# A change to a kernel

A Trainium2 kernel in raw Bass. Each change is traced through the code before it is run; then its result is given, and at the end why.

## The inputs

From the reference program:

~~~python
kernel_name = 'mk_cond_resid_d4_seqx_r8_055f47'
~~~

The reference program's inputs, by name, type and shape:

~~~text
x: float32 [8, 128, 512]
itok_B_2_6: int32 [8]
itok_B_1_7: int32 [8]
itok_B_0_23: int32 [8]
itok_Bx16_0_63: int32 [8, 16]
itok_B_207_1644: int32 [8]
L0_cond_W_gate: float32 [1376, 512]
L0_cond_W_up: float32 [1376, 512]
L0_cond_W_down: float32 [512, 1376]
L0_cond_A_gate: float32 [1, 16, 16, 512]
L0_cond_B_gate: float32 [1, 16, 1376, 16]
L0_cond_A_up: float32 [1, 16, 16, 512]
L0_cond_B_up: float32 [1, 16, 1376, 16]
L0_cond_A_down: float32 [1, 16, 16, 1376]
L0_cond_B_down: float32 [1, 16, 512, 16]
L1_cond_weight: float32 [512, 512]
L1_cond_bias: float32 [512]
L1_cond_lora_a_weights: float32 [8, 16, 512]
L1_cond_lora_b_weights: float32 [8, 512, 16]
L1_cond_scaling_factors: float32 [8]
L2_cond_W: float32 [512, 512]
L2_cond_b: float32 [512]
L2_cond_lora_As: float32 [32, 512, 16]
L2_cond_lora_Bs: float32 [32, 16, 512]
L3_cond_Wq: float32 [4096, 512]
L3_cond_Wk: float32 [1024, 512]
L3_cond_Wv: float32 [1024, 512]
L3_cond_Wo: float32 [512, 4096]
L3_cond_q_norm_w: float32 [128]
L3_cond_k_norm_w: float32 [128]
L3_cond_k_cache: float32 [64, 32, 8, 128]
L3_cond_v_cache: float32 [64, 32, 8, 128]
~~~

## The kernel

This version passes the check below. Parts that the changes do not touch are left out, as marked.

~~~python
from collections import namedtuple
from contextlib import ExitStack
import numpy as np
import concourse.bass as bass
from concourse import mybir
F32 = mybir.dt.float32
F32R = mybir.dt.float32r
I32 = mybir.dt.int32
F16 = mybir.dt.float16
ALU = mybir.AluOpType
ACT = mybir.ActivationFunctionType
AX = mybir.AxisListType
P = 128
B, S, H = 8, 128, 512
KT = H // P
R = 16
# ... lines 17 to 20 left out
BLK = 4
NT = B * S
TB = BLK * S
D, HQ, HK = 128, 32, 8
REP = HQ // HK
PAGES, PSIZE, NPP = 64, 32, 16
L = NPP * PSIZE
LT = L // P
NK = L + S
JT = NK // P
G = 2
NPAIR = HK // G
HP = G * REP
# ... lines 34 to 39 left out
FIRST = 1
# ... lines 41 to 43 left out
NCHUNK = 3 * KT + HP
PASSES = ((0, 0), (0, 1), (1, 0))
HALF = REP // 2
LIFT = 15.0 * float(np.log(2.0))
class Count:
    def __init__(self, sem, base=0):
        self.sem, self.base, self.n = sem, base, 0
# ... lines 51 to 53 left out
    def value(self, back=0):
        return self.base + (self.n - back)
def build_program(nc, a):
# ... lines 57 to 61 left out
    with ctx:
        def sem(name):
            return ctx.enter_context(nc.semaphore(name))
        def tensor(scope, name, shape, dt=F32):
            return scope.enter_context(nc.sbuf_tensor(name, shape, dt))
        bank = [ctx.enter_context(nc.psum_tensor(f"bank{i}", [P, 512], F32)) for i in range(2)]
        wide = [ctx.enter_context(nc.psum_tensor(f"wide{i}", [P, 1024], F32)) for i in range(2)]
        tail = [ctx.enter_context(nc.psum_tensor(f"tail{i}", [P, 512], F32)) for i in range(2)]
# ... lines 70 to 219 left out
        m_free = [sem(f"tokens_copied{i}") for i in range(2)]
# ... lines 221 to 248 left out
        with nc.Block() as block:
            @block.sync
            def _(sp):
# ... lines 252 to 266 left out
                own = adapter_of(0, R)
# ... lines 268 to 287 left out
                own = adapter_of(1, 8)
# ... lines 289 to 294 left out
                own = adapter_of(2, 32)
# ... lines 296 to 343 left out
            def _(pool):
                prepare, low_weights, number_keys, split_keys, clear_bias, run_attention = attention.gpsimd(pool)
# ... lines 346 to 556 left out
            def _(act_e):
                ac = nc.scalar
# ... lines 559 to 585 left out
                def high_silu(j):
                    for c in range(2):
# ... lines 588 to 590 left out
                        ac.activation(silu[:, c, :], gate_up_place(j, c, 0), ACT.Silu).then_inc(s_si, 1)
                def high_t():
                    for c in range(2):
                        for w in range(2):
                            act_e.wait_ge(s_tm, 2 * c + w + 1)
                            ac.copy(t_hl[:, w, half(c)], tm[:, w, :]).then_inc(s_thi, 1)
                def high_rows(i, dst):
                    act_e.wait_ge(s_rraw[i], 32)
                    ac.copy(dst[:, :, 0, :], rows_raw[:, :, :]).then_inc(s_rhi, 1)
                    ac.copy(dst[4 * R:8 * R, :, 1, :], rows_raw[4 * R:8 * R, :, :]).then_inc(s_rhi, 1)
                def high_down(j):
# ... lines 602 to 606 left out
                    ac.copy(wd_hl(j)[:, 0, :], w_raw[:, wd_slot(j), :]).then_inc(s_wdhi, 1)
                def high_act(n):
# ... lines 609 to 614 left out
                    ac.copy(act_hl[:, n % 2, 0, :], act[:, j, half(c)]).then_inc(s_acthi, 1)
# ... lines 616 to 622 left out
                def high_w12(i, dst):
                    act_e.wait_ge(s_w12[i], 16)
                    act_e.wait_ge(s_d, 2 * FT if i else FT + 6)
                    ac.copy(dst[:, 0], w_raw[:, :, :]).then_inc(s_w12hi, 1)
                def high_tail(stage):
# ... lines 628 to 630 left out
                    ac.copy(th[0:4 * R, stage % 2, 0, :], tm[0:4 * R, stage % 2, :]).then_inc(s_thih, 1)
                    ac.copy(th[:, stage % 2, 1, :], tm[:, stage % 2, :]).then_inc(s_thih, 1)
                def updated(stage):
                    c = stage % 2
                    for h in range(KT):
# ... lines 636 to 638 left out
                        ac.copy(x_half(0, h, c), in_samples(xT[:, h, half(c)])).then_inc(s_xh, 1)
                act_e.wait_ge(s_wr[0], 16)
                ac.copy(wT[:, 0, 0, 0, :, :], w_gu[:, 0, 0]).then_inc(s_whi0, 1)
                high_x(0)
                act_e.wait_ge(s_wup, 16)
                ac.copy(wT[:, 0, 1, 0, :, :], w_gu[:, 0, 1]).then_inc(s_whi0, 1)
# ... lines 645 to 716 left out
                def token(i):
                    act_e.wait_ge(m_full[0], i // 2 + 1)
                    ac.copy(x_tok[:, i, :], token_place(i)).then_inc(m_free[0], 1)
# ... lines 720 to 723 left out
            def _(dve):
                step = Count(s_dve)
                v = nc.vector
                def then(ins):
                    step.inc(ins)
                    dve.wait_ge(s_dve, step.value())
                def low_x0(c):
                    for k in range(KT):
                        dve.wait_ge(s_xhi0, c * KT + k + 1)
                        v.tensor_tensor(x_half(1, k, c), in_samples(xT[:, k, half(c)]), x_half(0, k, c), ALU.subtract).then_inc(s_xlo0, 1)
                def low_gate_up(j):
                    dve.wait_ge(s_whi0, 2 * j + 2)
                    v.tensor_tensor(wT[:, j % 2, :, 1, :, :], w_gu[:, j % 2], wT[:, j % 2, :, 0, :, :], ALU.subtract).then_inc(s_wlo0, 2)
                def low_first(w):
                    dve.wait_ge(s_whi0, w + 1)
                    v.tensor_tensor(wT[:, 0, w, 1, :, :], w_gu[:, 0, w], wT[:, 0, w, 0, :, :], ALU.subtract).then_inc(s_wlo0, 1)
                def low_b(n):
# ... lines 741 to 744 left out
                    v.tensor_tensor(b_hl[i][6 * R:8 * R, q, :], b_raw[i][6 * R:8 * R, q, :],
                                    flat(act_hl[6 * R:8 * R, n % 2], "i n")[:, 0:width], ALU.subtract).then_inc(s_blo, 1)
# ... lines 747 to 753 left out
                def low_t(c, w):
                    dve.wait_ge(s_thi, 2 * c + w + 1)
                    v.tensor_tensor(t_hl[2 * R:2 * 2 * R, w, half(c)], tm[2 * R:2 * 2 * R, w, :], t_hl[2 * R:2 * 2 * R, w, half(c)],
                                    ALU.subtract).then_inc(s_tlo, 1)
# ... lines 758 to 761 left out
                def low_down(j):
                    dve.wait_ge(s_wdhi, j + 1)
                    v.tensor_tensor(wd_hl(j)[:, 1, :], w_raw[:, wd_slot(j), :], wd_hl(j)[:, 0, :], ALU.subtract).then_inc(s_wdlo, 1)
                def low_act(n):
                    c, j = divmod(n, FT)
                    dve.wait_ge(s_acthi, n + 1)
                    v.tensor_tensor(act_hl[:, n % 2, 1, :], act[:, j, half(c)], act_hl[:, n % 2, 0, :], ALU.subtract).then_inc(s_actlo, 1)
                def low_rows(i, dst):
                    dve.wait_ge(s_rhi, 2 * i + 2)
                    v.tensor_tensor(dst[0:4 * R, :, 1, :], rows_raw[0:4 * R, :, :], dst[0:4 * R, :, 0, :], ALU.subtract).then_inc(s_rlo, 1)
                def low_a12(i, dst):
                    for c in range(2):
                        dve.wait_ge(s_a12hi, 2 * i + c + 1)
                        parts = [dst[:, c, :, p * BLK * R:(p + 1) * BLK * R].rearrange("p k (s r) -> p k s r", s=BLK) for p in range(2)]
                        v.tensor_tensor(parts[1], a12_raw[i][:, c * BLK:(c + 1) * BLK].rearrange("p s k r -> p k s r"), parts[0],
                                        ALU.subtract).then_inc(s_a12lo, 1)
                def low_w12(i, dst):
                    dve.wait_ge(s_w12hi, i + 1)
                    v.tensor_tensor(dst[:, 1], w_raw[:, :, :], dst[:, 0], ALU.subtract).then_inc(s_w12lo, 1)
# ... lines 781 to 788 left out
                def low_tail(stage):
                    c = stage % 2
                    dve.wait_ge(s_thih, 2 * stage + 2)
                    v.tensor_tensor(th[4 * R:8 * R, c, 0, :], tm[0:4 * R, c, :], th[0:4 * R, c, 0, :], ALU.subtract).then_inc(s_tloh, 1)
                def update(stage, bias, quarters=range(KT)):
                    c = stage % 2
                    for h in quarters:
                        dve.wait_ge(s_grp, stage * KT + h + 1)
                        if bias is None:
                            ins = v.tensor_tensor(xT[:, h, half(c)], quarter(stage, h), xT[:, h, half(c)], ALU.add)
                        else:
                            ins = v.scalar_tensor_tensor(xT[:, h, half(c)], quarter(stage, h), bias[:, h:h + 1], xT[:, h, half(c)], ALU.add, ALU.add)
                        ins.then_inc(s_x1, 1)
                def low_x(stage):
                    c = stage % 2
                    for h in range(KT):
                        dve.wait_ge(s_xh, stage * KT + h + 1)
                        v.tensor_tensor(x_half(1, h, c), in_samples(xT[:, h, half(c)]), x_half(0, h, c), ALU.subtract).then_inc(s_xl, 1)
# ... lines 807 to 840 left out
                angle, turned = trig_out[:, 0, :, :], trig_out[:, 1, :, :]
# ... lines 842 to 846 left out
                def reduced(i, shift):
# ... lines 848 to 858 left out
                    if i:
                        v.tensor_scalar(turned[:, 0, 0:1], pos[:, 0:1], 0.0, None, ALU.mult).then_inc(s_trig, 1)
# ... lines 861 to 872 left out
                def token(i):
                    dve.wait_ge(m_full[1], i // 2 + 1)
                    v.tensor_copy(x_tok[:, i, :], token_place(i)).then_inc(m_free[1], 1)
# ... lines 876 to 899 left out
                for j in range(FT):
# ... lines 901 to 906 left out
                    if j == 4:
                        for c in range(2):
                            dve.wait_ge(s_adhi, c + 1)
                            hi, lo = (ad_hl[:, :, c, i * BLK * R:(i + 1) * BLK * R].rearrange("p j (s r) -> p j s r", s=BLK) for i in range(2))
                            v.tensor_tensor(lo, ad_raw[:, c * BLK:(c + 1) * BLK, :].rearrange("p s (j r) -> p j s r", r=R), hi,
                                            ALU.subtract).then_inc(s_adlo, 1)
# ... lines 913 to 971 left out
                def low_quarter(h):
                    dve.wait_ge(s_xh, 5 * KT + h + 1)
                    v.tensor_tensor(x_half(1, h, 1), in_samples(xT[:, h, half(1)]), x_half(0, h, 1), ALU.subtract).then_inc(s_xl, 1)
# ... lines 975 to 979 left out
def build_attention(nc, a, tensor, sem, bank, wide, tail, ident, seq_f, table, prime, ss, var, rs, nt, mx, nm, den, rden, rden_rows, q_scale,
# ... lines 981 to 995 left out
    raw0, raw = (place(o, n, [P, REP, NK]) for n, o in (("first_raw", 135168), ("raw", 45056)))
    parts0, parts = ([place(o + i * 5120, f"{n}{i}", [P, 2, HALF, NK], F16) for i in range(2)] for n, o in (("first_parts", 45056), ("parts", 135168)))
    turned0 = place(82944, "turned0", [P, 2, HALF * JT, S], F16)
    turned = [[turned0[:, 0], turned0[:, 1]], [place(o, f"turned1_{i}", [P, HALF * JT, S], F16)[:, :, :] for i, o in enumerate((183296, 205824))]]
    spread = place(135168, "spread", [P, G, REP * S])
    k_raw = place(155648, "k_raw", [P, NPP, G, PSIZE])
    xTb = place(159744, "xTb", [P, 2, KT, S], F32R)
    bias = place(168960, "bias", [P, NK])
    kT = place(172032, "kT", [P, G, NK], F32R)
    kT_low = place(177152, "kT_low", [P, G, NK], F32R)
    qk = place(182272, "qk", [P, G, D])
# ... lines 1007 to 1019 left out
    s_k = sem("cached_keys_loaded")
# ... lines 1021 to 1023 left out
    s_khi = sem("cached_keys_high_part_ready")
# ... lines 1025 to 1034 left out
    s_kc = sem("new_keys_copied")
# ... lines 1036 to 1038 left out
    s_sfull = sem("scores_full")
# ... lines 1040 to 1047 left out
    s_o = sem("values_copied")
    s_y = sem("out_share_full")
    s_yadd = sem("out_share_copied")
    s_out = sem("out_share_stored")
    s_last = sem("last_out_loaded")
    s_lastadd = sem("last_share_added")
    s_laststored = sem("last_out_stored")
    s_ohi = sem("values_high_part_copied")
    t_full = [sem(f"probs_transposed{i}") for i in range(2)]
    t_free = [sem(f"probs_copied{i}") for i in range(2)]
    s_half = sem("probs_first_part_ready")
    s_rest = sem("probs_second_part_ready")
    s_turned = [[sem(f"probs_part{i}_turned{k}") for i in range(2)] for k in range(2)]
    s_th = [sem(f"turned_probs_high_part_ready{k}") for k in range(2)]
    s_tl = sem("turned_probs_low_part_ready")
    s_seen = sem("probs_seen_by_sync")
    c_full = [sem(f"chunk_full{i}") for i in range(2)]
    c_free = [sem(f"chunk_free{i}") for i in range(2)]
    FRONT, BACK = (3, 3), (1, 0)
    NHIGH = 3
# ... lines 1068 to 1076 left out
    def chunks_done(pair, count):
        return pair * NCHUNK + count
    def uses(slot):
        return len(range(slot, NCHUNK, NRING))
# ... lines 1081 to 1084 left out
    EARLY = {"next": ((), (0, 1), (2,), (), (3,), (4,), (5,)), "out": ((), (), (12,), (), (13, 14), (15,), ()), None: ((),) * 7}
    def late(extra, h):
        if extra == "next":
# ... lines 1088 to 1095 left out
    def turns(eng, turn):
# ... lines 1097 to 1100 left out
        for pair in range(NPAIR):
# ... lines 1102 to 1107 left out
            turn(pair, B - 1, before(pair * B + B - 1), True, True, True, "next" if more else None, True, more)
# ... lines 1109 to 1112 left out
    def gpsimd(pool):
# ... lines 1114 to 1116 left out
        def prepare():
            for i, primed in enumerate((s_vs, s_pv, s_carry, c_free[0], c_free[1], t_free[0], t_free[1],
                                        s_sfree, s_o, s_yadd, s_rope, s_klo)):
                nc.gpsimd.memset(prime[:, i:i + 1], 0.0).then_inc(primed, FIRST)
            nc.gpsimd.memset(prime[:, 17:18], 0.0).then_inc(s_sfull, HP)
# ... lines 1122 to 1124 left out
        def number_keys():
            nc.gpsimd.iota(key_no[:, :], [[1, L]], base=0, channel_multiplier=0,
                           allow_small_or_imprecise_dtypes=True).then_inc(s_keyno, 1)
        def clear_bias():
            nc.gpsimd.memset(bias[:, L:NK], 0.0).then_inc(s_keyno, 1)
        CARRIES = 8
        NCARRY = CARRIES * B
# ... lines 1132 to 1144 stand in the diff
            for i in range(first, end):
                pool.wait_ge(s_whi, chunks_done(pair, i + 1))
                nc.gpsimd.tensor_tensor(weight_place(i, 1), w_ring[i % NRING][:, :], weight_place(i, 0), ALU.subtract).then_inc(s_wlo, 1)
        def share_room(u, stored):
# ... lines 1149 to 1151 left out
        def add_share(u, b, n):
            pool.wait_ge(s_yadd, u + 1 + FIRST)
            carry(n)
            nc.gpsimd.dma_start(out[bass.ds(b, 1)].rearrange("o p h -> (o p) h"), y[:, :], accum_op=ALU.add).then_inc(s_out, 16)
        def split_values(u, n, high_too):
            if high_too:
                pool.wait_ge(s_vnew, u + 1)
                pool.wait_ge(s_v, u * (16 * NPP) + 16 * NPP)
                pool.wait_ge(s_pv, u * G + FIRST)
                carry(n)
                nc.gpsimd.tensor_copy(vt[0][:, :, :], v_raw[:, :, :]).then_inc(s_vhi, 1)
                pool.wait_ge(s_vhi, u + 1)
            else:
# ... lines 1165 to 1179 stand in the diff
                pool.wait_ge(s_th[0], u + 1)
                pool.wait_ge(s_tl, u * 2 + 1)
            carry(n)
            nc.gpsimd.tensor_copy(prT[1][:, k * HALF:(k + 1) * HALF].rearrange("p h j q -> p (h j) q"), turned[k][1]).then_inc(s_tl, 1)
        def turn(pair, b, n, share, then_x, extra=None, rest_low=None, left=()):
            u = unit(pair, b)
            own = chunk_pair(pair, extra)
            first_turn = extra and share is None
            if then_x is not None:
                pool.wait_ge(s_q1, u + 1)
                carry(n)
                if first_turn:
                    pool.wait_ge(s_xs[0], 16 * BLK)
                load_x(then_x)
                n = n + 1
            if extra == "next":
                pool.wait_ge(s_rope, u * G + 1 + FIRST)
                low_weights(own, 0, 2)
            if share is not None:
                add_share(u - 2, share, n)
# ... lines 1200 to 1206 stand in the diff
            if extra == "next":
                low_weights(own, 2, 6)
            elif extra == "out" and not first_turn:
                low_weights(own, 3 * KT, 4 * KT)
            if first_turn:
                pool.wait_ge(s_grp, 6 * KT)
                clear_bias()
            share_room(u, share is not None)
            if first_turn:
# ... lines 1216 to 1218 left out
                pool.wait_ge(s_step, u * NSTEP + MASKED)
                low_weights(own, 3 * KT, 3 * KT + 2)
                for i in range(2):
                    pool.wait_ge(m_full[i], B // 2)
# ... lines 1223 to 1252 stand in the diff
            turn(0, 1, 7, None, 2, left=LEFT)
            BEGUN = 14
            with pool.Fori(0, NPAIR - 1) as pair:
                with pool.Fori(0, B - 3) as b:
                    turn(pair, b + 2, pair * NCARRY + b * CARRIES + BEGUN, b, b + 3)
                turn(pair, B - 1, pair * NCARRY + (BEGUN + CARRIES * (B - 3)), B - 3, 0, "next")
# ... lines 1259 to 1267 left out
        return prepare, low_weights, number_keys, split_keys, clear_bias, run
    def sync(sp):
        def pages_of(site, b):
            held = [sp.alloc_register(f"page{site}_{j}") for j in range(NPP)]
            sp.load(held, table[0:1, bass.ds(b, 1), :].rearrange("p b j -> p (b j)"))
            return [sp.snap(r, donate=True, min_val=0, max_val=PAGES - 1) for r in held]
        def load_keys(pair, b, pages):
            sp.wait_ge(s_klo, unit(pair, b) + FIRST)
            for j, page in enumerate(pages):
                sp.dma_start(k_raw[:, j, :, :].rearrange("p g s -> p (g s)"),
                             k_pages[bass.ds(page * NPAIR + pair, 1)].rearrange("o d n -> (o d) n")).then_inc(s_k, 16)
        def load_rope(pair, b):
            sp.wait_ge(s_rope, unit(pair, b) * G + FIRST)
            sp.dma_start(rope[:, :, :].rearrange("p i d -> p (i d)"),
                         rope_scratch[bass.ds(b, 1)].rearrange("o p n -> (o p) n")).then_inc(s_ropel, 16)
        def load_values(pair, b, pages):
            sp.wait_ge(s_vs, unit(pair, b) + FIRST)
            for j, page in enumerate(pages):
                i = j % (P // PSIZE)
                sp.dma_start(v_raw[i * PSIZE:(i + 1) * PSIZE, j // (P // PSIZE), :],
                             v_pages[bass.ds(page * NPAIR + pair, 1)].rearrange("o s n -> (o s) n")).then_inc(s_v, 16)
        def load_weights(pair, first, end):
            for i in range(first, end):
                if not isinstance(pair, int) or i >= NRING:
                    sp.wait_ge(s_wlo, room(pair, i))
                chunk = a["pair_weights"][pair * NCHUNK + i] if isinstance(pair, int) else a["pair_weights"][bass.ds(pair * NCHUNK + i, 1)].rearrange("o p n -> (o p) n")
# ... lines 1294 to 1310 stand in the diff
            load_rope(pair, b)
            turn_probs(unit(pair, b) - 1)
            load_values(pair, b, pages)
        def run():
            with sp.Fori(0, NPAIR - 1) as pair:
# ... lines 1316 to 1330 left out
                load_weights(pair + 1, 4 * KT, NCHUNK)
# ... lines 1332 to 1342 left out
    def tensor_engine(pe, rest):
        def turn(pair, b, before, front, back, share, extra, projected, ahead):
            n, u, w = unit(pair, b), unit(pair, b - 1), unit(pair, b - 2)
            full = [Count(c, before[i]) for i, c in enumerate(c_full)]
            def begin(i):
                pe.wait_ge(c_free[i], full[i].value() + FIRST)
            first_turn = isinstance(b, int) and b == 0
# ... lines 1350 to 1378 left out
            def probs_wide(g, w):
                pe.wait_ge(s_exp, u * HP + HP)
                pe.wait_ge(t_free[w], u + FIRST)
# ... lines 1382 to 1390 left out
            def values(g, w):
                pe.wait_ge(s_phi, u * 3 + w + 1)
                sums(g, (2 * w, 2 * w + 1), (0, 1), 0)
                pe.wait_ge(t_free[w], u + 1 + FIRST)
# ... lines 1395 to 1400 left out
            def score(h):
                if h < 2:
                    pe.wait_ge(t_free[h], n + FIRST)
                    pe.wait_ge(s_sfree, n * HP + FIRST)
                else:
                    pe.wait_ge(s_sfree, n * HP + (h - 1) + FIRST)
# ... lines 1407 to 1413 left out
                last.then_inc(s_sfull, 1)
# ... lines 1415 to 1430 left out
            def output(place, of, h0, m):
                g = h0 // REP
                if g:
                    pe.wait_ge(s_ohi, of * G + g + 1)
                else:
                    pe.wait_ge(s_o, of * G + 1 + FIRST)
                for o_part, w_parts in ((0, (0, 1)), (1, (0,))):
                    if g and o_part:
                        pe.wait_ge(s_o, of * G + g + 1 + FIRST)
# ... lines 1440 to 1444 left out
            if share:
                pe.wait_ge(s_wlo, chunks_done(pair, 0) if isinstance(b, int) and b < 2 else chunks_done(pair, NCHUNK))
# ... lines 1447 to 1457 left out
            if back:
                for k in range(2):
                    pe.wait_ge(s_th[k], u + 1)
                pe.wait_ge(s_vs, u + 1 + FIRST)
                pe.wait_ge(s_o, u * G + FIRST)
# ... lines 1463 to 1469 left out
            if front:
                if not back:
                    rest.fourth_quarter()
                pe.wait_ge(s_rope, n * G + 2 + FIRST)
# ... lines 1474 to 1483 left out
            if back:
                pe.wait_ge(s_yadd, u + FIRST)
# ... lines 1486 to 1491 left out
            if front:
                begin(0)
                pe.wait_ge(s_klo, n + 1 + FIRST)
                if not back:
                    for i in range(2):
                        pe.wait_ge(m_free[i], BLK // 2)
                    pe.wait_ge(s_x1, 5 * KT + 2)
                for h in range(HP):
                    if h == REP:
                        pe.wait_ge(c_free[1], rotated + FIRST)
# ... lines 1502 to 1506 left out
                if not back:
                    for i in range(2):
                        pe.wait_ge(m_free[i], B // 2)
        turns(pe, turn)
    def scalar(act):
        ac = nc.scalar
        def high_weights(pair, i):
            act.wait_ge(s_wl[i % NRING], loaded(pair, i))
            ac.copy(weight_place(i, 0), w_ring[i % NRING][:, :]).then_inc(s_whi, 1)
        def turn(pair, b, before, front, back, share, extra, projected, ahead, rest):
# ... lines 1517 to 1521 left out
            def squares(i, h0, m, first=None):
                for h in range(m):
                    head = bank[i][:, h * D:(h + 1) * D]
                    if m == G:
                        to = head
                    else:
                        to = (wide[0][:, i * H:(i + 1) * H] if back else first_squares[:, i, :])[:, h * D:(h + 1) * D]
                    last = ac.activation(to, head, ACT.Square, accum_out=ss[:, h0 + h:h0 + h + 1])
                    if h == 0 and first:
                        last.then_inc(first, 1)
                last.then_inc(c_free[i], 1)
            def high(bank_no, nth, dst, src):
                act.wait_ge(c_full[bank_no], before[bank_no] + nth)
                ac.copy(dst, src).then_inc(s_high, 1)
            def high_probs(w):
                act.wait_ge(t_full[w], u + 1)
                if not front:
                    act.wait_ge(s_ph, 1)
                ac.copy(prT[0][:, :, 2 * w:2 * w + 2, :].rearrange("p h j q -> p j h q"),
                        wide[w][:, :].rearrange("p (j h q) -> p j h q", j=2, h=REP)).then_inc(s_phi, 1)
            def high_turned(of, k, swapped):
                act.wait_ge(s_turned[k][0], of * 16 + 16)
                act.wait_ge(s_rest, of * REP + HALF * (k + 1))
                if swapped:
                    act.wait_ge(s_turned[k][1], 16)
                ac.copy(prT[0][:, k * HALF:(k + 1) * HALF].rearrange("p h j q -> p (h j) q"), turned[k][0]).then_inc(s_th[k], 1)
            def copy_values(g):
                act.wait_ge(s_norm, u * G + g + 1)
# ... lines 1550 to 1555 stand in the diff
                act.wait_ge(s_pv, n * G + FIRST)
                ac.copy(vt[0][:, :, :], v_raw[:, :, :]).then_inc(s_vhi, 1)
            def exponential(h):
                act.wait_ge(s_nm, n * HP + h + 1)
                scores = probs(h)
                ac.activation(scores, scores, ACT.Exp, bias=nm[:, h:h + 1], scale=q_scale[:, 0, head(h)],
                              accum_out=den[:, h:h + 1]).then_inc(s_exp, 1)
            def early(place):
                for i in EARLY[extra if back else None][place]:
# ... lines 1565 to 1567 left out
                    high_weights(chunk_pair(pair, extra), i)
            def store_shares():
                act.wait_ge(s_rden, u * 2 + 2)
                for i in range(P // BLOCK):
                    act.dma_start(share_scratch[:, i * BLOCK:(i + 1) * BLOCK], rden_rows[i * BLOCK:i * BLOCK + HP, :]).then_inc(s_den, 16)
            def spread_shares():
                act.wait_ge(s_den, u * (16 * P // BLOCK) + 16 * P // BLOCK)
                act.wait_ge(s_turned[0][1], u * 16 + 16)
# ... lines 1576 to 1595 stand in the diff
                squares(1, 0, REP)
                early(0)
                arrive()
                squares(0, REP + G, REP, s_q1)
                if not back:
                    act.wait_ge(s_xs[0], 16 * BLK)
                    for i in range(3 * KT, 4 * KT):
                        high_weights(pair, i)
            if back:
# ... lines 1605 to 1610 stand in the diff
                ac.copy(y[:, :], tail[1][:, :]).then_inc(s_yadd, 1)
            if back:
                spread_shares()
            early(2)
            if front:
                high(1, 2, qT[:, 0, :], bank[1][:, :])
                early(3)
                high(0, 3, kT[:, :, L:NK], bank[0][:, 0:G * S].rearrange("p (g c) -> p g c", g=G))
# ... lines 1619 to 1622 left out
            if front:
                high(1, 3, qT[:, 1, :], bank[1][:, :])
            if back:
                high_probs(1)
                act.wait_ge(c_full[0], before[0] + (4 if front else 1))
                ac.copy(prT[0][:, :, JT - 1, :], bank[0][:, :].rearrange("p (h q) -> p h q", h=REP)).then_inc(s_phi, 1)
                copy_values(0)
            early(6)
            if front and back and extra:
                high_values()
            if back and not front:
# ... lines 1634 to 1636 left out
            if front:
                for h in range(HP):
                    for i in late(extra, h):
                        high_weights(chunk_pair(pair, extra), i)
                    exponential(h)
                    if back and h == 0:
                        copy_values(1)
                    if not back and h in (1, 3):
# ... lines 1645 to 1651 stand in the diff
                act.wait_ge(s_xs[1], 16 * (BLK - 2))
        def first_rope():
            ac.copy(rope[:, :, :], rope_all[:, 0].rearrange("p i j d -> p (i j) d")).then_inc(s_ropel, 16)
        def run(rest):
            turns(act, lambda *args: turn(*args, rest))
        return high_weights, first_rope, run
    def vector(dve, rest):
        v = nc.vector
        half = D // 2
        def turn(pair, b, before, front, back, share, extra, projected, ahead):
# ... lines 1662 to 1664 left out
            def then(ins):
                at.inc(ins)
                dve.wait_ge(s_step, at.value())
# ... lines 1668 to 1675 left out
            def root_begin():
                dve.wait_ge(c_free[0], before[0] + 2 + FIRST)
                then(v.tensor_scalar(var[:, :], ss[:, :], 1.0 / D, EPS, ALU.mult, ALU.add))
                then(v.tensor_scalar(rs[:, :].bitcast(I32), var[:, :].bitcast(I32), -0.5, float(0x5F3759DF), ALU.mult, ALU.add))
            def newton(to):
# ... lines 1681 to 1683 left out
                then(v.scalar_tensor_tensor(to, t_, 1.5, y_, ALU.add, ALU.mult))
            def scales():
                v.tensor_scalar(q_scale[:, 0, :], root, SCALE, None, ALU.mult)
                then(v.tensor_scalar(q_scale[:, 1, :], root, -SCALE, None, ALU.mult))
            def rotate(h0, m0, kinds):
                for k0, m, kind, q in kinds:
                    o, s = ra[:, k0:k0 + m, :], spare[:, k0 - h0:k0 - h0 + m, :]
                    cos_w, sin_w = (rope[:, 2 * kind + i:2 * kind + i + 1, :] for i in range(2))
                    v.tensor_tensor(o, q, cos_w.to_broadcast([P, m, D]), ALU.mult)
                    v.tensor_tensor(s[:, :, 0:half], q[:, :, half:D], sin_w[:, :, 0:half].to_broadcast([P, m, half]), ALU.mult)
                    last = v.tensor_tensor(s[:, :, half:D], q[:, :, 0:half], sin_w[:, :, half:D].to_broadcast([P, m, half]), ALU.mult)
                    if k0 == 0:
                        last.then_inc(s_q0, 1)
                then(last)
                return v.tensor_tensor(ra[:, h0:h0 + m0, :], ra[:, h0:h0 + m0, :], spare[:, 0:m0, :], ALU.add)
            keys_in_psum = tail[0][:, 0:G * D].rearrange("p (h d) -> p h d", d=D)
            first_q, second_q = (bank[i][:, :].rearrange("p (h d) -> p h d", d=D) for i in (1, 0))
            def low_probs(w):
                if not front:
                    dve.wait_ge(s_pv, u * G + 1 + FIRST)
                dve.wait_ge(s_phi, u * 3 + w + 1)
                low, high_part = (t[:, :, 2 * w:2 * w + 2, :].rearrange("p h j q -> p j h q") for t in (prT[1], prT[0]))
                v.tensor_tensor(low, wide[w][:, :].rearrange("p (j h q) -> p j h q", j=2, h=REP), high_part, ALU.subtract).then_inc(t_free[w], 1)
            def low_new():
# ... lines 1708 to 1717 stand in the diff
                dve.wait_ge(s_high, n * NHIGH + nth)
                v.tensor_tensor(dst, src, high_part, ALU.subtract).then_inc(c_free[i], 1)
            def mask_max(h):
                dve.wait_ge(s_sfull, n * HP + h + 1 + HP)
                v.memset(tick[:, 0:1], 0.0)
                scores = wide[h % 2][:, :].rearrange("p (c k) -> p c k", c=2)[:, :, 0:NK // 2]
                masked = pr[h - REP][:, :] if h >= REP else (raw if back else raw0)[:, h, :]
                v.tensor_tensor_reduce(halves(masked), scores, halves(bias[:, :]), 1.0, -3.0e38, ALU.add, ALU.max,
                                       mx[:, h:h + 1]).then_inc(s_sfree, 1)
                dve.wait_ge(s_sfree, n * HP + h + 1 + FIRST)
                v.tensor_scalar(nm[:, h:h + 1], mx[:, h:h + 1], q_scale[:, 1, head(h)], LIFT, ALU.mult, ALU.add).then_inc(s_nm, 1)
            def mask_keys():
                then(v.tensor_scalar(bias[:, 0:L], key_no[:, :], seq_f[:, bass.ds(b, 1)], NEG, ALU.is_ge, ALU.mult))
            def shares():
                dve.wait_ge(s_exp, u * HP + HP)
                v.reciprocal(rden[:, 0:HP], den[:, :]).then_inc(s_rden, 1)
                dve.wait_ge(s_rden, u * 2 + 1)
                v.transpose(rden_rows[:, :], rden[:, :]).then_inc(s_rden, 1)
            def normalise(g):
                dve.wait_ge(s_pv, u * G + g + 1 + FIRST)
                dve.wait_ge(s_spread, u * 16 + 16)
                v.tensor_tensor(tail[g][:, :], tail[g][:, :], spread[:, g, :], ALU.mult).then_inc(s_norm, 1)
            def low_values(g):
                dve.wait_ge(s_ohi, u * G + g + 1)
                v.tensor_tensor(oT[:, g, 1, :], tail[g][:, :], oT[:, g, 0, :], ALU.subtract).then_inc(s_o, 1)
            if front:
# ... lines 1744 to 1750 stand in the diff
                dve.wait_ge(c_free[0], before[0] + 2 + FIRST)
                rotate(REP + G, REP, ((REP + G, REP, 0, second_q),)).then_inc(s_rope, 1)
            if front:
                root_begin()
                for to in (rs[:, :], rs[:, :], root):
                    newton(to)
# ... lines 1757 to 1759 left out
                if back:
                    rotate(REP + G, REP, ((REP + G, REP, 0, second_q),)).then_inc(s_rope, 1)
                low(1, 1, qT_low[:, 0, :], bank[1][:, :], qT[:, 0, :])
                if not back:
                    rest.update(2)
                low(2, 0, kT_low[:, :, L:NK], bank[0][:, 0:G * S].rearrange("p (g c) -> p g c", g=G), kT[:, :, L:NK])
# ... lines 1766 to 1772 left out
            if front:
                low(3, 1, qT_low[:, 1, :], bank[1][:, :], qT[:, 1, :])
            if back:
                low_probs(1)
                low_new()
                if front:
                    mask_keys()
                normalise(0)
                if not front:
# ... lines 1782 to 1787 left out
            if front:
                for h in range(HP):
# ... lines 1790 to 1793 left out
                        low_values(0)
                    if back and h == 3:
                        low_values(1)
                    if not back and h < 2:
# ... lines 1798 to 1805 stand in the diff
    return Attention(sync, gpsimd, tensor_engine, scalar, vector)
_NAMES = ["itok_B_2_6", "itok_B_1_7", "itok_B_0_23", "itok_Bx16_0_63", "itok_B_207_1644",
          "L1_cond_bias", "L1_cond_scaling_factors", "L2_cond_b",
          "L3_cond_q_norm_w",
          "L3_cond_k_norm_w"]
def laid_out(inputs):
# ... lines 1812 to 1830 left out
    for i, (first, end) in enumerate(B_TILES):
# ... lines 1832 to 1838 left out
    for pair in range(NPAIR):
        heads, group = slice(pair * HP * D, (pair + 1) * HP * D), slice(pair * G * D, (pair + 1) * G * D)
# ... lines 1841 to 1856 left out
~~~

## The check

Each version is built for the chip and then run in the instruction-level simulator with its race detector on. The run must end, and the outputs must be finite and agree with the reference within bounds. A version can fail by a data race, a semaphore race, a deadlock, NaN or inf, wrong values, a read of memory that it has not written, or a refusal by the build. The simulator fills memory that was never written with NaN and refuses most reads of bytes that still belong to an earlier tile.

## Change 1, to the kernel above

~~~diff
--- before.py
+++ after.py
@@ -1132,13 +1132,17 @@
         def carry(n):
             pool.wait_ge(s_carry, n + FIRST)
             nc.gpsimd.tensor_tensor(tick[:, 2:3], tick[:, 1:2], tick[:, 1:2], ALU.add).then_inc(s_carry, 1)
-        def split_keys(u, n):
-            pool.wait_ge(s_k, u * (16 * NPP) + 16 * NPP)
-            pool.wait_ge(s_sfull, u * HP + HP)
-            carry(n)
+        def split_keys(u, n, high_too=True):
             cached = kT[:, :, 0:L].rearrange("p g (j s) -> p j g s", s=PSIZE)
-            nc.gpsimd.tensor_copy(cached, k_raw[:, :, :, :]).then_inc(s_khi, 1)
-            pool.wait_ge(s_khi, u + 1)
+            if high_too:
+                pool.wait_ge(s_k, u * (16 * NPP) + 16 * NPP)
+                pool.wait_ge(s_sfull, u * HP + HP)
+                carry(n)
+                nc.gpsimd.tensor_copy(cached, k_raw[:, :, :, :]).then_inc(s_khi, 1)
+                pool.wait_ge(s_khi, u + 1)
+            else:
+                pool.wait_ge(s_khi, u + 1)
+                carry(n)
             nc.gpsimd.tensor_tensor(kT_low[:, :, 0:L].rearrange("p g (j s) -> p j g s", s=PSIZE), k_raw[:, :, :, :], cached,
                                     ALU.subtract).then_inc(s_klo, 1)
         def low_weights(pair, first, end):
@@ -1165,15 +1169,15 @@
                 pool.wait_ge(s_vhi, u + 1)
                 carry(n)
             nc.gpsimd.tensor_tensor(vt[1][:, :, :], v_raw[:, :, :], vt[0][:, :, :], ALU.subtract).then_inc(s_vs, 1)
-        def halve(u, n, k, first_turn, rest_too):
+        def halve(u, n, k, first_turn):
             pool.wait_ge(s_exp, u * HP + HALF * (k + 1))
             carry(n)
             src, dst = (raw0, parts0) if first_turn else (raw, parts)
-            heads = src[:, k * HALF:(k + 1) * HALF, :]
-            nc.gpsimd.tensor_copy(dst[k][:, 0], heads).then_inc(s_half, 1)
-            if rest_too:
-                pool.wait_ge(s_half, u * 2 + k + 1)
-                nc.gpsimd.tensor_tensor(dst[k][:, 1], heads, dst[k][:, 0], ALU.subtract).then_inc(s_rest, HALF)
+            nc.gpsimd.tensor_copy(dst[k][:, 0], src[:, k * HALF:(k + 1) * HALF, :]).then_inc(s_half, 1)
+        def make_rest(u, k, first_turn):
+            pool.wait_ge(s_half, u * 2 + k + 1)
+            src, dst = (raw0, parts0) if first_turn else (raw, parts)
+            nc.gpsimd.tensor_tensor(dst[k][:, 1], src[:, k * HALF:(k + 1) * HALF, :], dst[k][:, 0], ALU.subtract).then_inc(s_rest, HALF)
         def low_turned(u, n, k):
             pool.wait_ge(s_turned[k][1], u * 16 + 16)
             if k:
@@ -1200,7 +1204,7 @@
                 n = n + 1
             if not first_turn:
                 pool.wait_ge(s_rope, u * G + G + FIRST)
-                split_keys(u, n)
+                split_keys(u, n, not extra)
                 n = n + 1
             if left:
                 low_weights(0, *left)
@@ -1223,30 +1227,32 @@
                 pool.wait_ge(s_xlast, 16 * (B // 4))
                 split_values(u, n, True)
                 for k in range(2):
-                    halve(u, n + 1 + k, k, True, False)
-                low_weights(own, 3 * KT + 2, 4 * KT)
+                    halve(u, n + 1 + k, k, True)
+                make_rest(u, 0, True)
             else:
                 split_values(u, n, not extra)
                 if extra == "next":
                     low_weights(own, 6, 8)
                 elif extra == "out":
                     low_weights(own, 4 * KT, 4 * KT + 1)
-                halve(u, n + 1, 0, False, not extra)
+                halve(u, n + 1, 0, False)
+                if extra != "next":
+                    make_rest(u, 0, False)
                 if extra == "next":
-                    low_weights(own, 2 * KT, 2 * KT + 2)
+                    low_weights(own, 2 * KT, 3 * KT)
                 elif extra == "out":
-                    low_weights(own, 4 * KT + 1, 4 * KT + 3)
-                halve(u, n + 2, 1, False, not extra and then_x is not None)
-                if extra == "next":
-                    low_weights(own, 2 * KT + 2, 3 * KT)
-                elif extra == "out":
-                    low_weights(own, 4 * KT + 3, NCHUNK)
+                    low_weights(own, 4 * KT + 1, 4 * KT + 2)
+                halve(u, n + 2, 1, False)
+                if extra == "out":
+                    low_weights(own, 4 * KT + 2, NCHUNK)
+                elif not extra and then_x is not None:
+                    make_rest(u, 1, False)
             low_turned(u, n + 3, 0)
+            low_turned(u, n + 4, 1)
             if first_turn:
                 pool.wait_ge(s_init[1], 16 * BLK)
-                low_weights(own, 4 * KT, LEFT[0])
-            low_turned(u, n + 4, 1)
-        LEFT = (NCHUNK - 2, NCHUNK)
+                low_weights(own, 3 * KT + 2, LEFT[0])
+        LEFT = (4 * KT, NCHUNK)
         MASKED = NSTEP
         def run(rest_low):
             turn(0, 0, 1, None, 1, "out", rest_low)
@@ -1294,17 +1300,16 @@
                 sp.dma_start(w_ring[i % NRING][:, :], chunk).then_inc(s_wl[i % NRING], 16)
         def turn_probs(u, first_turn=False):
             src = parts0 if first_turn else parts
-            for k in range(2):
-                if k:
+            for k, i in ((0, 0), (1, 0), (0, 1), (1, 1)) if first_turn else ((0, 0), (0, 1), (1, 0), (1, 1)):
+                if (k, i) == (1, 0):
                     sp.wait_ge(s_sfull, u * HP + 2 * HP)
                     sp.sem_inc(s_seen, 1)
-                for i in range(2):
-                    if i:
-                        sp.wait_ge(s_rest, u * REP + HALF * (k + 1))
-                    else:
-                        sp.wait_ge(s_half, u * 2 + k + 1)
-                    sp.sem_inc(s_seen, 1)
-                    sp.dma_start_transpose(turned[k][i], src[k][:, i].rearrange("p h n -> p (h n)")).then_inc(s_turned[k][i], 16)
+                if i:
+                    sp.wait_ge(s_rest, u * REP + HALF * (k + 1))
+                else:
+                    sp.wait_ge(s_half, u * 2 + k + 1)
+                sp.sem_inc(s_seen, 1)
+                sp.dma_start_transpose(turned[k][i], src[k][:, i].rearrange("p h n -> p (h n)")).then_inc(s_turned[k][i], 16)
         def load_unit(site, pair, b):
             pages = pages_of(site, b)
             load_keys(pair, b, pages)
@@ -1550,6 +1555,10 @@
                 ac.copy(oT[:, g, 0, :], tail[g][:, :]).then_inc(s_ohi, 1)
             def probs(h):
                 return pr[h - REP][:, :] if h >= REP else (raw if back else raw0)[:, h, :]
+            def high_keys():
+                act.wait_ge(s_k, n * (16 * NPP) + 16 * NPP)
+                act.wait_ge(s_sfull, n * HP + HP)
+                ac.copy(kT[:, :, 0:L].rearrange("p g (j s) -> p j g s", s=PSIZE), k_raw[:, :, :, :]).then_inc(s_khi, 1)
             def high_values():
                 act.wait_ge(s_vnew, n + 1)
                 act.wait_ge(s_v, n * (16 * NPP) + 16 * NPP)
@@ -1576,20 +1585,18 @@
                 act.dma_start(spread[:, :, :].rearrange("p g n -> p (g n)"),
                               share_scratch.rearrange("(o h) p -> o (h p)", o=1).to_broadcast([P, HP * P])).then_inc(s_spread, 16)
             keys_in_psum = tail[0][:, 0:G * D].rearrange("p (h d) -> p h d", d=D)
-            def new_keys_values(n):
+            def new_keys_values(n, to):
                 arrive()
                 act.wait_ge(s_vs, n + FIRST)
                 ac.copy(v_raw[:, LT, :], bank[0][:, G * D:2 * G * D]).then_inc(s_vnew, 1)
                 act.wait_ge(s_rope, n * G + FIRST)
-                if back:
-                    act.wait_ge(s_o, u * G + 1 + FIRST)
-                ac.copy(keys_in_psum if back else qk[:, :, :], bank[0][:, 0:G * D].rearrange("p (h d) -> p h d", d=D)).then_inc(s_kc, 1)
+                ac.copy(to, bank[0][:, 0:G * D].rearrange("p (h d) -> p h d", d=D)).then_inc(s_kc, 1)
                 act.wait_ge(s_kc, n + 1)
                 squares(0, REP, G)
             if projected:
                 full0.n += 1
             elif front:
-                new_keys_values(n)
+                new_keys_values(n, qk[:, :, :])
                 rest.token(2)
             if front:
                 act.wait_ge(s_q0, n + 1)
@@ -1605,6 +1612,8 @@
                 store_shares()
                 high_turned(u, 1, not share)
             early(1)
+            if front and back and extra:
+                high_keys()
             if share:
                 act.wait_ge(s_yfree, n)
                 act.wait_ge(s_y, w + 1)
@@ -1645,7 +1654,11 @@
                         rest.token(h + 3)
                     if ahead and h == (REP + 1 if back else HP - 1):
                         full0.n = (TURN if back else FRONT)[0]
-                        new_keys_values(n + 1)
+                        if back:
+                            act.wait_ge(s_o, u * G + 1 + FIRST)
+                        else:
+                            act.wait_ge(m_free[0], B // 2)
+                        new_keys_values(n + 1, keys_in_psum)
                 high_turned(n, 0, not back)
             if not back:
                 act.wait_ge(s_xlast, 16 * (B // 4))
@@ -1708,10 +1721,10 @@
                 dve.wait_ge(s_phi, u * 3 + 3)
                 v.tensor_tensor(prT[1][:, :, JT - 1, :], bank[0][:, :].rearrange("p (h q) -> p h q", h=REP), prT[0][:, :, JT - 1, :],
                                 ALU.subtract).then_inc(c_free[0], 1)
-            def rest_of(h):
-                dve.wait_ge(s_half, n * 2 + h // HALF + 1)
-                first, second = ((parts if back else parts0)[h // HALF][:, i, h % HALF, :] for i in range(2))
-                v.tensor_tensor(second, (raw if back else raw0)[:, h, :], first, ALU.subtract).then_inc(s_rest, 1)
+            def rest_of(h, of_first=False):
+                dve.wait_ge(s_half, (0 if of_first else n * 2) + h // HALF + 1)
+                first, second = ((parts0 if of_first else parts)[h // HALF][:, i, h % HALF, :] for i in range(2))
+                v.tensor_tensor(second, (raw0 if of_first else raw)[:, h, :], first, ALU.subtract).then_inc(s_rest, 1)
             def halves(t):
                 return t.rearrange("p (c k) -> p c k", c=2)
             def low(nth, i, dst, src, high_part):
@@ -1744,7 +1757,10 @@
                 arrive()
                 dve.wait_ge(s_ropel, n * 16 + 16)
                 dve.wait_ge(s_kc, n + 1)
-                then(rotate(0, REP + G, ((0, REP, 0, first_q), (REP, G, 1, keys_in_psum if share else qk[:, :, :]))))
+                then(rotate(0, REP + G, ((0, REP, 0, first_q), (REP, G, 1, keys_in_psum if back else qk[:, :, :]))))
+            if back and not share and front:
+                for h in range(HALF, REP):
+                    rest_of(h, True)
             if back:
                 shares()
             else:
@@ -1798,8 +1814,12 @@
                         rest.low_x(h)
                     if not back and h in (2, 4):
                         rest.token(h + 3)
-                for h in range(0 if extra or not back else REP if ahead else HALF, REP):
-                    rest_of(h)
+                    if extra == "next" and h == REP + 1:
+                        for i in range(HALF):
+                            rest_of(i)
+                if back and (extra or not ahead):
+                    for h in range(HALF, REP):
+                        rest_of(h)
                 assert at.n == NSTEP, at.n
         dve.wait_ge(s_keyno, 3)
         turns(dve, turn)
~~~

### Trace

1. Hunks in order.
- `split_keys(u, n, high_too)`: the `kT` high copy moves to ACT when `extra` is set. Touches `kT`, `k_raw`, `s_khi`, `s_klo`.
- `halve` loses its second half, which becomes `make_rest` (`parts[k][:, 1]`, `s_rest` +HALF).
- `split_keys(u, n, not extra)` at the call.
- Pool turn body: new placement of `make_rest`, `low_weights` and `low_turned`; `LEFT` becomes (16, 20).
- `turn_probs`: first-turn order becomes (0,0), (1,0), (0,1), (1,1).
- ACT: `high_keys` added; `new_keys_values(n, to)` takes its destination; the `s_o` wait moves to the caller, with `m_free[0]` for the first turn.
- DVE: `rest_of(h, of_first)`; keys come from `tail[0]` if `back`; unit 0's heads 2 and 3 move into turn 1; the "next" heads 0 and 1 move to `h == REP + 1`.

2. `s_khi`: can ACT's and Pool's increments be confused? Pool's `else` arm waits `s_khi >= u + 1` and then subtracts. ACT's `high_keys` waits `s_sfull >= n*HP + HP`. Since `s_sfull` is primed with HP, that means every score of unit n-1 is done. Those scores waited for `s_klo` of unit n-1, which follows `s_khi` of unit n-1. So the increments form one chain. The same `s_sfull` wait covers the overwrite of `kT` against the PE's reads, and `load_keys` waits `s_klo` before refilling `k_raw`. ACT calls it under `front and back and extra`, Pool skips under `extra` when not first turn. Closed.

3. Keys in `tail[0]` for unit 1: the writer is ACT in turn 0 (`new_keys_values(n + 1, keys_in_psum)`), the reader DVE in turn 1 with `back` true, after `s_kc >= 2`. Name and place agree. The earlier tenant of `tail[0]` appears to be the tokens, guarded by `m_free[0] >= B // 2`; `token_place` is not printed. Unit 0 goes through `qk` on both sides. A ScalarE read of PSUM with an fp32 write to PSUM is legal. No fault printed.

4. `s_rest` totals, REP = 4 and HALF = 2.
- Unit 0: Pool +2, DVE in turn 1 heads 2, 3: +2. Sum 4.
- Middle turn (not extra, `then_x` given): Pool +2, +2. Sum 4.
- "next": Pool none, DVE heads 0, 1 and then 2, 3. Sum 4.
- "out" (not first): Pool +2, DVE +2. Sum 4.
- Last turn, not ahead: Pool +2, DVE +2. Sum 4.
Counts agree everywhere, so the thresholds `u*REP + 2` and `u*REP + 4` are reachable.

5. Which increments meet each threshold? "out" and last turn: Pool runs `halve(0)`, `make_rest(u, 0)`, `halve(1)`. DVE's `rest_of(2)` waits `s_half >= n*2 + 2`, which `halve(1)` raises, and that is queued behind `make_rest`. The Trainium skill says each Q7 core takes instructions in order, and an instruction completes only when all eight are done. So all cores have finished `make_rest` by the time `halve(1)` completes, and DVE's two increments come after Pool's +2. Closed there.

6. The first turn has another order. Pool: `for k in range(2): halve(u, n + 1 + k, k, True)` and only then `make_rest(u, 0, True)`. So `s_half` reaches 2 before `make_rest` has run. DVE in turn 1: `dve.wait_ge(s_half, 0 + 1 + 1)`, that is `s_half >= 2`, then `.then_inc(s_rest, 1)` twice. That wait does not cover Pool's `make_rest(0, 0)`.

7. Does another wait of DVE cover it? Before `rest_of(2, True)` DVE passes `arrive()`, `s_ropel >= 32` and `s_kc >= 2`.
- `s_kc = 2` comes from ACT's `new_keys_values(1, ...)`. It waits `s_vs >= 2` (Pool's `split_values(0)`, queued before the halves), `s_rope >= 3` and `m_free[0]`. ACT's `high_turned(0, 0, True)`, which waits on `s_rest`, comes after it in ACT's program.
- `s_ropel = 32` comes from sync's `load_rope(0, 1)`, placed before `turn_probs(0)`.
- `arrive()` is not printed; it presumably waits for a PE projection. Among the PE's printed waits that lead back to `make_rest` are `s_th[k] >= u + 1` in turn 1's `back` block. `s_th[1]` needs `high_turned(0, 1)`, which needs `s_rest >= 4`, which needs this very `rest_of`. So `arrive()` cannot stand behind that block without a deadlock.
- DVE's own turn 0 waits, as printed, name `s_sfull`, `s_sfree` and tokens; none follows `make_rest`.
No printed line orders Pool's +2 before DVE's +1, +1.

8. Who waits? Sync at (0,1): `sp.wait_ge(s_rest, 0*4 + 2)`. ACT's `high_turned(0, 0, True)`: `s_rest >= 2`. Two histories meet the value 2: Pool's single +2, or DVE's two +1 for heads 2 and 3. `make_rest` covers 1280 elements per partition with two inputs, about 2.6 cycles each at 1.2 GHz, near 2.8 µs. DVE's two 640-element subtracts take near 0.8 µs each. By these figures alone, if DVE is ready when `s_half` becomes 2, it finishes first. In the second history sync transposes `parts0[0][:, 1]` while Pool is still writing it. In the usual timing DVE arrives later, since `s_kc = 2` follows `exponential(7)` and `halve(1)` only needs four exponentials. The wait is still ambiguous by order. This is the old arrangement's lost property: before, all four unit 0 increments came from DVE.

9. Follow-on: ACT's `spread_shares` writes `spread` at 135168, over `raw0` heads 0 and 1, after `s_turned[0][1] >= 16`. That rests on the same ambiguous wait, so it inherits the hazard.

10. Deadlock check of the first turn. Pool's `low_turned(0, n + 4, 1)` needs `s_turned[1][1]`, hence DVE's turn 1 `rest_of`, which needs `s_kc`, `s_rope` and `s_half`. Those need nothing Pool queues later. `rest_of` precedes `shares()`, so ACT's `store_shares` is fine. `low_weights(own, 14, 16)` now sits behind `low_turned`; sync's `room` waits on it only for a ring shorter than 6, and `NRING` is not printed.

11. "next": DVE at `h == 5` waits for `halve(0)`, which sits behind `low_weights(own, 6, 8)`. ACT's `late` is not printed, so which h raises `s_whi` for chunk 7 cannot be settled. `turned[k]` and `parts` reuse in that turn keeps its waits.

12. Weighing. Totals, the key split and the PSUM place hold. The first-turn `s_rest` ordering does not: two engines' increments are unordered in front of `s_rest >= 2`. It can be met by different increments on any schedule, while the data race behind it and the possible `late` deadlock depend on timing or unseen lines. The forecast is a semaphore race on `s_rest` in unit 0; a hidden wait inside `arrive()` is the remaining way to pass.

Verdict before the run: it fails with a semaphore race (chance of passing: 24 in 100).

### Result

The version failed with a semaphore race.

~~~text
SemaphoreRace: SP (I-592) waits for semaphore $241 probs_second_part_ready >= 2, which can be met by Pool (I-2050) (incremented it to 2) and also by DVE (I-10586) (incremented it to 3), DVE (I-10588) (incremented it to 4): on hardware the wait may pass after either.
~~~

## Trying a fix

Steps 6 to 8 already found this fault: SP's `s_rest >= 2` is met by Pool's `make_rest` at 2, while DVE's `rest_of(2, True)` and `rest_of(3, True)`, reported at 3 and 4, wait only for `s_half`. DVE must wait for Pool's two counts first, ahead of its loop.

~~~diff
--- before.py
+++ after.py
@@ -1760,4 +1760,5 @@
                 then(rotate(0, REP + G, ((0, REP, 0, first_q), (REP, G, 1, keys_in_psum if back else qk[:, :, :]))))
             if back and not share and front:
+                dve.wait_ge(s_rest, HALF)
                 for h in range(HALF, REP):
                     rest_of(h, True)
~~~

DVE's increments now follow Pool's single +2, so both `s_rest >= 2` waits of SP and ACT have one meaning, and the write to `spread` follows Pool's read of `raw0`. No deadlock is visible: `make_rest(u, 0, True)` needs the fourth exponential and turn 0 work, nothing of DVE's turn 1. The totals stay at 4. The remaining risk is a second fault in the moved `low_weights`, in `late`, or in the key path, which this race may have hidden. Chance of passing: 80 in 100.

The patched version passed the check.

The run confirms that DVE's wait for HALF orders the counts without a deadlock; it was not run on a chip. It cures the fault. It gives up the free order of Pool's `make_rest(u, 0, True)` and DVE's subtracts for heads 2 and 3, which write other bytes. Another place is Pool's first turn, with `make_rest` between the two `halve` calls; that version was not run. No hunk was tested alone.

## Why change 1 failed

The rule is the message's own: the wait "may pass after either". An increment that could help to meet a wait in place of those that it counts must be ordered after that wait, or after the increments that it counts.

A chip could be harmed: by the code, if DVE finished first, SP would transpose `parts0[0][:, 1]` while Pool still wrote it. That order is not run. Before the change all four unit 0 increments came from DVE in order, and this protected the wait.

The trace in hindsight. Step 6 decided it, and step 8 names the same wait and the same two incrementers as the message.

Step 7's list of DVE's turn 0 waits is incomplete: `s_ropel`, `s_kc`, `c_free[0]` and `s_high` are printed as well, and by the printed lines none of them follows `make_rest` either.

Recounted: step 4's sums of 4 per unit, step 7's `s_kc` 2, `s_ropel` 32 and `s_rope` 3, and step 8's 1280 and 640 elements all hold.

Step 7 rests on a guess about the unprinted `arrive()`; the result settles that no hidden wait there ordered the two engines. Steps 10 and 11 left `NRING` and `late` open. The patched version keeps those lines unchanged, so neither deadlock doubt was a fault under the check. Step 9 is false: in turn 1 ACT runs `high_turned(u, 1, not share)` before `spread_shares()`, and its wait for `s_rest >= 4` needs Pool's +2 as well as DVE's two. So the write to `spread` already followed Pool's read of `raw0` before the repair.

To carry over. When part of the work behind a counted semaphore moves to another engine, check that each threshold can be reached only by the increments it stands for. A guard that relied on queue order (`halve(1)` after `make_rest(0)`) must be rechecked in every turn whose order differs.
